# A change to a kernel

A Trainium2 kernel in raw Bass for eight cores. Each change is traced through the code before it is run; then its result is given, and at the end why.

## The inputs

From the reference program:

~~~python
kernel_name = 'mk_recurrent_d1_jaxref_1024_ae3cca'
def setup_inputs(seed: int = 0):
    np.random.seed(seed)
    _w = jnp.asarray
    def _L0_attn_setup():
        import jax, jax.numpy as jnp
        import numpy as np
        B_SZ, L, H, P = (4, 4096, 1024, 1024)
        R_MIN, R_MAX, MAX_PHASE = (0.0, 1.0, 6.28)
        key = jax.random.key(seed)
        ks = jax.random.split(key, 8)
        inputs = jax.random.normal(ks[0], (B_SZ, L, H), dtype=jnp.float32)
        u1 = jax.random.uniform(ks[1], (P,))
        nu = -0.5 * jnp.log(u1 * (R_MAX ** 2 - R_MIN ** 2) + R_MIN ** 2)
        nu_log = jnp.log(nu)
        u2 = jax.random.uniform(ks[2], (P,))
        theta_log = jnp.log(MAX_PHASE * u2)
        B_re = jax.random.normal(ks[3], (P, H)) * jnp.sqrt(0.5 / P)
        B_im = jax.random.normal(ks[4], (P, H)) * jnp.sqrt(0.5 / P)
        C_re = jax.random.normal(ks[5], (H, P)) * jnp.sqrt(1.0 / H)
        C_im = jax.random.normal(ks[6], (H, P)) * jnp.sqrt(1.0 / H)
        D = jax.random.normal(ks[7], (H,))
        diag_lambda = jnp.exp(-jnp.exp(nu_log) + 1j * jnp.exp(theta_log))
        gamma_log = jnp.log(jnp.sqrt(1.0 - jnp.abs(diag_lambda) ** 2))
        return {'inputs': inputs, 'nu_log': nu_log.astype(jnp.float32), 'theta_log': theta_log.astype(jnp.float32), 'B_re': B_re.astype(jnp.float32), 'B_im': B_im.astype(jnp.float32), 'C_re': C_re.astype(jnp.float32), 'C_im': C_im.astype(jnp.float32), 'D': D.astype(jnp.float32), 'gamma_log': gamma_log.astype(jnp.float32)}
    _L0_attn_in = _L0_attn_setup()
    def _L0_ffn_setup():
        import jax, jax.numpy as jnp
        import numpy as np
        HIDDEN = 1024
        INTER = 4096
        key = jax.random.key(seed)
        k1, k2, k3, k4, k5 = jax.random.split(key, 5)
        hidden_states = jax.random.normal(k1, (4, 2048, HIDDEN), dtype=jnp.float32)
        W1 = jax.random.normal(k2, (HIDDEN, INTER), dtype=jnp.float32) * (1.0 / np.sqrt(HIDDEN))
        b1 = jax.random.normal(k3, (INTER,), dtype=jnp.float32) * 0.02
        W2 = jax.random.normal(k4, (INTER, HIDDEN), dtype=jnp.float32) * (1.0 / np.sqrt(INTER))
        b2 = jax.random.normal(k5, (HIDDEN,), dtype=jnp.float32) * 0.02
        return {'hidden_states': hidden_states, 'W1': W1, 'b1': b1, 'W2': W2, 'b2': b2}
    _L0_ffn_in = _L0_ffn_setup()
    _d = {
        "L0_attn_inputs": _L0_attn_in["inputs"],
        "L0_attn_nu_log": _L0_attn_in["nu_log"],
        "L0_attn_theta_log": _L0_attn_in["theta_log"],
        "L0_attn_B_re": _L0_attn_in["B_re"],
        "L0_attn_B_im": _L0_attn_in["B_im"],
        "L0_attn_C_re": _L0_attn_in["C_re"],
        "L0_attn_C_im": _L0_attn_in["C_im"],
        "L0_attn_D": _L0_attn_in["D"],
        "L0_attn_gamma_log": _L0_attn_in["gamma_log"],
        "L0_ffn_W1": _L0_ffn_in["W1"],
        "L0_ffn_b1": _L0_ffn_in["b1"],
        "L0_ffn_W2": _L0_ffn_in["W2"],
        "L0_ffn_b2": _L0_ffn_in["b2"],
    }
    _x0 = _d["L0_attn_inputs"]
    _d["L0_attn_inputs"] = jax.random.normal(jax.random.fold_in(jax.random.key(seed), 1), (8, 8192, 1024), dtype=_x0.dtype)
    del _x0
    return _d
~~~

## The kernel

This version passes the check below.

~~~python
import numpy as np
from contextlib import ExitStack
import concourse.bass as bass
import concourse.mybir as mybir
from concourse.bass_utils import run_bass_kernel_spmd
F32 = mybir.dt.float32
BF16 = mybir.dt.bfloat16
AF = mybir.ActivationFunctionType
ALU = mybir.AluOpType
H = 1024
I = 4096
T = 8192
N = 512
NSTEP = T // N
CH = H // 128
CI = I // 128
TB = N // 128
EPS = 1e-5
PI = float(np.pi)
TWO_PI = float(2 * np.pi)
RND_M = 12582912.0
ORDER = []
for _i in range(4):
    ORDER += [("B", _i), ("W1", 2 * _i), ("W1", 2 * _i + 1)]
ORDER += [("W2", _i) for _i in range(8)] + [("C", _i) for _i in range(4)]
NCH = len(ORDER)
PLACE = {c: i for i, c in enumerate(ORDER)}
RING = 6
KEEP_STEP = [4, 5, 5, 3, 4, 5, 5, 3, 4, 2, 5, 4, 1, 5, 3, 0, 4, 5, 2, 4, 3, 0, 5, 4]
LAST_KEEP = max(KEEP_STEP)
BY_DMA = LAST_KEEP + 1
def is_cast(n):
    return n // NCH <= KEEP_STEP[n % NCH]
def is_kept(n):
    return n // NCH == KEEP_STEP[n % NCH]
CASTS, LOADS, KEEPS = [], [], []
for _n in range(NCH * NSTEP):
    _mine = range(_n % RING, _n + 1, RING)
    CASTS.append(sum(is_cast(j) for j in _mine))
    LOADS.append(sum(not is_cast(j) for j in _mine))
    KEEPS.append(sum(is_kept(j) for j in _mine))
def build_program():
    nc = bass.Bass("TRN2", target_bir_lowering=False)
    x_d = nc.dram_tensor("x", [T, H], F32, kind="ExternalInput")
    w_d = nc.dram_tensor("w", [NCH, 128, 4096], F32, kind="ExternalInput")
    par_d = nc.dram_tensor("par", [128, 56], F32, kind="ExternalInput")
    dv_d = nc.dram_tensor("Dv", [H], F32, kind="ExternalInput")
    b2_d = nc.dram_tensor("b2", [H], F32, kind="ExternalInput")
    out_d = nc.dram_tensor("out", [T, H], F32, kind="ExternalOutput")
    wb_d = nc.dram_tensor("wb", [NCH, 128, 4096], BF16, kind="Internal")
    es = ExitStack()
    def sb(name, shape, dtype):
        return es.enter_context(nc.sbuf_tensor(name, shape, dtype))
    def sem(name):
        return es.enter_context(nc.semaphore(name))
    ring = [sb(f"ring{i}", [128, 4096], BF16) for i in range(RING)]
    cS = sb("cS", [128, CH * N], F32)
    sS = sb("sS", [128, CH * N], F32)
    pq = sb("pq", [128, 4 * N], F32)
    yy = sb("yy", [128, 2 * N], F32)
    xsr = sb("xsr", [128, CH * N], BF16)
    xsi = sb("xsi", [128, CH * N], BF16)
    h1 = sb("h1", [128, CI * N], BF16)
    xt = [sb(f"xt{i}", [128, TB * H], F32) for i in range(2)]
    xn = sb("xn", [128, TB * H], BF16)
    xT = sb("xT", [128, CH * N], BF16)
    gg = sb("gg", [128, TB * 512], F32)
    d_rep = sb("d_rep", [128, H], F32)
    b2_rep = sb("b2_rep", [128, H], F32)
    par = sb("par_s", [128, 56], F32)
    ab = sb("ab", [128, 64], F32)
    st = sb("st", [128, 48], F32)
    carry = sb("carry", [128, 2 * CH], F32)
    lad = sb("lad", [128, 10 * 16], F32)
    tiny8 = sb("tiny8", [128, 8], F32)
    tiny = sb("tiny", [128, 2], F32)
    lnp = sb("lnp", [128, 16], F32)
    gmv = sb("gmv", [128, 8], F32)
    ident = sb("ident", [128, 128], BF16)
    PS = es.enter_context(nc.psum_tensor("PS", [128, 4096], F32))
    def bk(b, n=1):
        return PS[:, b * 512:(b + n) * 512]
    d_par = sem("d_par")
    d_rows = sem("d_rows")
    d_x0 = [sem(f"d_x0_{i}") for i in range(TB)]
    d_x = [sem(f"d_x{i}") for i in range(2)]
    d_cast = [sem(f"d_cast{i}") for i in range(RING)]
    d_w = [sem(f"d_w{i}") for i in range(RING)]
    d_keep = [sem(f"d_keep{i}") for i in range(RING)]
    d_xT = sem("d_xT")
    d_out = sem("d_out")
    d_b0 = sem("d_b0")
    t_bu = sem("t_bu")
    t_w1 = sem("t_w1")
    t_w2c = sem("t_w2c")
    t_w2 = sem("t_w2")
    t_c = sem("t_c")
    t_xT = sem("t_xT")
    a_tab = sem("a_tab")
    a_vv = sem("a_vv")
    a_h1 = sem("a_h1")
    a_sqrt = sem("a_sqrt")
    a_norm = sem("a_norm")
    a_xT = sem("a_xT")
    a_g = sem("a_g")
    v_seq = sem("v_seq")
    v_tab = sem("v_tab")
    v_eps = sem("v_eps")
    v_ln = sem("v_ln")
    v_u = sem("v_u")
    v_xs = sem("v_xs")
    v_f = sem("v_f")
    v_c = sem("v_c")
    v_out = sem("v_out")
    p_id = sem("p_id")
    nu, th, gam, b1 = par[:, 0:8], par[:, 8:16], par[:, 16:24], par[:, 24:56]
    r_tab = ab[:, 0:8]
    gam_t = ab[:, 8:16]
    c512 = ab[:, 16:24]
    sdp = ab[:, 32:48]
    def x_rows(k, tb):
        return bass.AP(x_d.ap().tensor, (k * N + tb * 128) * H, [[H, 128], [1, H]])
    def x_landed(k):
        return d_x[k % 2], 16 * TB * ((k + 1) // 2)
    def out_rows(k, tb, first=0, last=H):
        return bass.AP(out_d.ap().tensor, (k * N + tb * 128) * H + first,
                       [[H, 128], [1, last - first]])
    def consumed(n):
        k, (kind, i) = n // NCH, ORDER[n % NCH]
        if kind == "B":
            return t_bu, 8 * k + 2 * i + 2
        if kind == "W1":
            return t_w1, 32 * k + 4 * i + 4
        if kind == "W2":
            if i % 4 < 3:
                return t_w2c, 6 * k + 3 * (i // 4) + i % 4 + 1
            return t_w2, 8 * k + 4 * (i // 4) + 4
        return t_c, 8 * k + 4 * (i // 2) + 4
    def landed(n):
        if is_cast(n):
            return d_cast[n % RING], 16 * CASTS[n]
        return d_w[n % RING], 16 * LOADS[n]
    def kept(n):
        return d_keep[n % RING], 16 * KEEPS[n]
    def first_kept(n):
        return KEEP_STEP[n % NCH] * NCH + n % NCH
    def sync_program(eng):
        def slot_free(n):
            eng.wait_ge(*consumed(n - RING))
            if is_kept(n - RING):
                eng.wait_ge(*kept(n - RING))
        def keep(n):
            eng.wait_ge(*landed(n))
            eng.dma_start(bass.AP(wb_d.ap().tensor, (n % NCH) * 128 * 4096,
                                  [[4096, 128], [1, 4096]]),
                          ring[n % RING][:, :]).then_inc(d_keep[n % RING], 16)
        for tb in range(TB):
            eng.dma_start(xt[0][:, tb * H:(tb + 1) * H], x_rows(0, tb)).then_inc(d_x0[tb], 16)
        for n in range(NCH * NSTEP):
            k, c = n // NCH, n % NCH
            if not is_cast(n):
                slot_free(n)
                eng.wait_ge(*kept(first_kept(n)))
                eng.dma_start(ring[n % RING][:, :],
                              bass.AP(wb_d.ap().tensor, c * 128 * 4096,
                                      [[4096, 128], [1, 4096]])).then_inc(d_w[n % RING], 16)
            if n >= RING - 1 and is_kept(n - RING + 1):
                keep(n - RING + 1)
            if c == 22 and BY_DMA <= k + 1 < NSTEP:
                eng.wait_ge(t_w1, 32 * (k + 1))
                for tb in range(TB):
                    eng.wait_ge(a_norm, TB * (k + 1) + tb + 1)
                    eng.dma_start_transpose(
                        bass.AP(xT, tb * 128, [[CH * N, 128], [N, CH], [1, 128]]),
                        xn[:, tb * H:(tb + 1) * H]).then_inc(d_xT, 16)
            if c in (6, 7) and k >= 1:
                for tb in (2 * c - 12, 2 * c - 11):
                    eng.wait_ge(v_out, 8 * (k - 1) + 4 + tb + 1)
                    eng.dma_start(out_rows(k - 1, tb), xt[(k - 1) % 2][:, tb * H:(tb + 1) * H]
                                  ).then_inc(d_out, 16)
            if c in (9, 11, 13, 15) and k + 1 < NSTEP:
                if k == 0:
                    eng.wait_ge(*consumed(n - RING))
                else:
                    eng.wait_ge(d_out, 16 * TB * k)
                tb = (c - 9) // 2
                eng.dma_start(xt[(k + 1) % 2][:, tb * H:(tb + 1) * H], x_rows(k + 1, tb)
                              ).then_inc(d_x[(k + 1) % 2], 16)
        k = NSTEP - 1
        for h in range(2):
            for tb in range(TB):
                eng.wait_ge(v_out, 8 * k + 4 * h + tb + 1)
                o = h * 512
                eng.dma_start(out_rows(k, tb, o, o + 512),
                              xt[k % 2][:, tb * H + o:tb * H + o + 512]).then_inc(d_out, 16)
        eng.wait_ge(d_rows, 32)
        eng.wait_ge(d_out, 16 * TB * (NSTEP + 1))
    def gpsimd_program(eng):
        eng.memset(pq[:, 0:128], 1.0).then_inc(p_id, 1)
        eng.wait_ge(p_id, 1)
        eng.affine_select(pq[:, 128:256], pq[:, 0:128], [[1, 128]], ALU.is_equal, 0.0,
                          base=0, channel_multiplier=-1).then_inc(p_id, 1)
        eng.wait_ge(d_x0[1], 16)
        for n in range((LAST_KEEP + 1) * NCH):
            if not is_cast(n):
                continue
            if n >= RING:
                eng.wait_ge(*consumed(n - RING))
                if is_kept(n - RING):
                    eng.wait_ge(*kept(n - RING))
            o = 0
            if n == 0:
                o = 2048
                eng.dma_start(ring[0][:, :o], bass.AP(w_d.ap().tensor, 0, [[4096, 128], [1, o]])
                              ).then_inc(d_b0, 16)
            eng.dma_start(ring[n % RING][:, o:],
                          bass.AP(w_d.ap().tensor, (n % NCH) * 128 * 4096 + o,
                                  [[4096, 128], [1, 4096 - o]])
                          ).then_inc(d_cast[n % RING], 16)
            if n == 12:
                for dst, src in ((d_rep, dv_d), (b2_rep, b2_d)):
                    eng.dma_start(dst[:, :], bass.AP(src.ap().tensor, 0, [[0, 128], [1, H]])
                                  ).then_inc(d_rows, 16)
    def tensor_program(eng):
        def chunk(k, kind, i):
            n = k * NCH + PLACE[(kind, i)]
            eng.wait_ge(*landed(n))
            return ring[n % RING]
        def transposes(k, c):
            b = c % 4 + (4 if k == 0 else 0)
            if c >= 4:
                eng.wait_ge(a_xT, 8 * k + c - 3)
            elif k >= 1:
                eng.wait_ge(v_c, 8 * (k - 1) + c + 1)
            for tb in range(TB):
                inst = eng.matmul(bk(b)[:, tb * 128:(tb + 1) * 128],
                                  xn[:, tb * H + c * 128:tb * H + (c + 1) * 128],
                                  ident[:, :], start=True, stop=True)
            inst.then_inc(t_xT, 1)
        def bu_first():
            eng.wait_ge(d_b0, 16)
            w = ring[0]
            for c in range(4):
                transposes(0, c)
            for kc in range(CH):
                eng.wait_ge(a_xT, kc + 1)
                for comp in range(2):
                    inst = eng.matmul(bk(comp), w[:, comp * 1024 + kc * 128:
                                                  comp * 1024 + kc * 128 + 128],
                                      xT[:, kc * N:(kc + 1) * N],
                                      start=(kc == 0), stop=(kc == CH - 1))
                if kc + 4 < CH:
                    transposes(0, kc + 4)
            inst.then_inc(t_bu, 1)
        def bu(k, i):
            w = chunk(k, "B", i)
            for mi in range(2):
                m = 2 * i + mi
                if k == 0 and m == 0:
                    continue
                if m >= 2:
                    eng.wait_ge(a_vv, 8 * k + m - 1)
                elif k >= 1:
                    eng.wait_ge(v_c, 8 * (k - 1) + 2 * m + 2)
                for comp in range(2):
                    for kc in range(CH):
                        o = mi * 2048 + comp * 1024 + kc * 128
                        inst = eng.matmul(bk(2 * (m % 2) + comp), w[:, o:o + 128],
                                          xT[:, kc * N:(kc + 1) * N],
                                          start=(kc == 0), stop=(kc == CH - 1))
                inst.then_inc(t_bu, 1)
        def w1(k, i):
            w = chunk(k, "W1", i)
            for ml in range(4):
                mi = 4 * i + ml
                if mi >= 4:
                    eng.wait_ge(a_h1, 32 * k + mi - 3)
                elif k >= 1:
                    eng.wait_ge(v_c, 8 * (k - 1) + 4 + mi + 1)
                for kc in range(CH):
                    o = ml * 1024 + kc * 128
                    inst = eng.matmul(bk(4 + mi % 4), w[:, o:o + 128],
                                      xT[:, kc * N:(kc + 1) * N],
                                      start=(kc == 0), stop=(kc == CH - 1))
                inst.then_inc(t_w1, 1)
        def w2(k, i):
            w = chunk(k, "W2", i)
            q = i % 4
            if i < 4:
                eng.wait_ge(a_h1, 32 * k + 8 * q + 8)
            for tb in range(TB):
                for kl in range(8):
                    o = (q * 8 + kl) * N + tb * 128
                    inst = eng.matmul(bk(i - q + tb), h1[:, o:o + 128], w[:, kl * 512:(kl + 1) * 512],
                                      start=(q == 0 and kl == 0), stop=(q == 3 and kl == 7),
                                      skip_group_check=True)
                if q == 3:
                    inst.then_inc(t_w2, 1)
            if q < 3:
                inst.then_inc(t_w2c, 1)
        def cx(k, h):
            w = [chunk(k, "C", 2 * h), chunk(k, "C", 2 * h + 1)]
            for tb in range(TB):
                eng.wait_ge(v_f, 8 * k + 4 * h + tb + 1)
                for comp, xs in ((0, xsr), (1, xsi)):
                    for pc in range(CH):
                        o = pc * N + tb * 128
                        inst = eng.matmul(bk(4 * h + tb), xs[:, o:o + 128],
                                          w[comp][:, pc * 512:(pc + 1) * 512],
                                          start=(comp == 0 and pc == 0),
                                          stop=(comp == 1 and pc == CH - 1))
                inst.then_inc(t_c, 1)
                if h == 1 and tb % 2 == 0 and k + 1 < BY_DMA:
                    eng.wait_ge(a_norm, TB * (k + 2))
                    for c in range(2 * tb, 2 * tb + 4):
                        transposes(k + 1, c)
        eng.wait_ge(v_tab, 1)
        eng.wait_ge(a_norm, TB)
        bu_first()
        for k in range(NSTEP):
            if k < BY_DMA:
                eng.wait_ge(a_xT, 8 * (k + 1))
            else:
                eng.wait_ge(d_xT, 16 * TB * (k + 1 - BY_DMA))
            for i in range(4):
                bu(k, i)
                w1(k, 2 * i)
                w1(k, 2 * i + 1)
            eng.wait_ge(a_vv, 8 * (k + 1))
            for i in range(8):
                w2(k, i)
            eng.wait_ge(v_xs, 8 * (k + 1))
            cx(k, 0)
            cx(k, 1)
    def scalar_program(eng):
        def ln_root(k):
            eng.wait_ge(v_eps, k + TB)
            eng.activation(lnp[:, 8 * (k % 2):8 * (k % 2) + 4], lnp[:, 8 * (k % 2):8 * (k % 2) + 4],
                           AF.Sqrt).then_inc(a_sqrt, 1)
        def norm(k):
            eng.wait_ge(v_ln, k + TB)
            eng.wait_ge(v_u, 8 * k)
            if k <= BY_DMA:
                eng.wait_ge(t_xT, 8 * k)
            else:
                eng.wait_ge(d_xT, 16 * TB * (k - BY_DMA))
            for tb in range(TB):
                o = 8 * (k % 2) + tb
                eng.activation(xn[:, tb * H:(tb + 1) * H], xt[k % 2][:, tb * H:(tb + 1) * H],
                               AF.Identity, scale=lnp[:, o:o + 1], bias=lnp[:, o + 4:o + 5]
                               ).then_inc(a_norm, 1)
        def first_root(tb):
            eng.wait_ge(v_eps, tb + 1)
            eng.activation(lnp[:, tb:tb + 1], lnp[:, tb:tb + 1], AF.Sqrt).then_inc(a_sqrt, 1)
        def first_norm(tb):
            eng.wait_ge(v_ln, tb + 1)
            eng.activation(xn[:, tb * H:(tb + 1) * H], xt[0][:, tb * H:(tb + 1) * H],
                           AF.Identity, scale=lnp[:, tb:tb + 1], bias=lnp[:, tb + 4:tb + 5]
                           ).then_inc(a_norm, 1)
        def evict_xT(k, c):
            eng.wait_ge(t_xT, 8 * k + c + 1)
            eng.activation(xT[:, c * N:(c + 1) * N], bk(c % 4 + (4 if k == 0 else 0)), AF.Identity).then_inc(a_xT, 1)
        def evict_vv(k, m):
            eng.wait_ge(t_bu, 8 * k + m + 1)
            if 8 * k + m >= 4:
                eng.wait_ge(v_u, 8 * k + m - 3)
            v = xn[:, (m % 4) * 2 * N:(m % 4 + 1) * 2 * N]
            eng.activation(v, bk(2 * (m % 2), 2), AF.Identity,
                           scale=gam_t[:, m:m + 1]).then_inc(a_vv, 1)
        def evict_h1(k, mi):
            eng.wait_ge(t_w1, 32 * k + mi + 1)
            eng.activation(h1[:, mi * N:(mi + 1) * N], bk(4 + mi % 4), AF.Relu,
                           bias=b1[:, mi:mi + 1]).then_inc(a_h1, 1)
        def gate(k, h):
            for tb in range(TB):
                eng.wait_ge(v_f, 8 * k + 4 * h + tb + 1)
                g = gg[:, tb * 512:(tb + 1) * 512]
                eng.activation(g, g, AF.Silu).then_inc(a_g, 1)
        eng.dma_start(par[:, :], par_d.ap()).then_inc(d_par, 16)
        eng.wait_ge(d_par, 16)
        eng.activation(nu, nu, AF.Exp).then_inc(a_tab, 1)
        eng.wait_ge(a_tab, 1)
        eng.activation(r_tab, nu, AF.Exp, scale=-1.0).then_inc(a_tab, 1)
        eng.activation(gam_t, gam, AF.Exp).then_inc(a_tab, 1)
        eng.activation(th, th, AF.Exp).then_inc(a_tab, 1)
        first_root(0)
        first_norm(0)
        first_root(1)
        first_root(2)
        first_norm(1)
        first_root(3)
        first_norm(2)
        first_norm(3)
        eng.wait_ge(v_tab, 3)
        eng.activation(lad[:, 8:16], ab[:, 48:56], AF.Sin).then_inc(a_tab, 1)
        eng.activation(lad[:, 0:8], ab[:, 56:64], AF.Sin).then_inc(a_tab, 1)
        for c in range(CH):
            evict_xT(0, c)
        for k in range(NSTEP):
            for i in range(4):
                evict_vv(k, 2 * i)
                evict_vv(k, 2 * i + 1)
                for ml in range(8):
                    evict_h1(k, 8 * i + ml)
            if k + 1 < NSTEP:
                ln_root(k + 1)
                norm(k + 1)
            gate(k, 0)
            gate(k, 1)
            if k + 1 < BY_DMA:
                for c in range(CH):
                    evict_xT(k + 1, c)
    def vector_program(eng):
        count = {}
        def mark(inst, sem_=v_seq):
            count[sem_.name] = count.get(sem_.name, 0) + 1
            inst.then_inc(sem_, 1)
            return sem_, count[sem_.name]
        def view(t, off, dims):
            return bass.AP(t, off, dims)
        def mv(tb):
            return gmv[:, 2 * tb:2 * tb + 2]
        def ln_stats(k):
            eng.wait_ge(*x_landed(k))
            for tb in range(TB):
                for j in range(2):
                    done = mark(eng.bn_stats(st[:, tb * 12 + 6 * j:tb * 12 + 6 * j + 6],
                                             xt[k % 2][:, tb * H + 512 * j:tb * H + 512 * j + 512]))
            o = 8 * (k % 2)
            eng.wait_ge(*done)
            for tb in range(TB):
                agg = mark(eng.bn_aggr(mv(tb), st[:, tb * 12:tb * 12 + 12]))
            eng.wait_ge(*agg)
            mark(eng.tensor_scalar(lnp[:, o:o + 4], view(gmv, 1, [[8, 128], [2, 4]]), EPS, None,
                                   ALU.add), v_eps)
        def ln_finish(k):
            o = 8 * (k % 2)
            eng.wait_ge(a_sqrt, k + TB)
            t = mark(eng.reciprocal(lnp[:, o:o + 4], lnp[:, o:o + 4]))
            eng.wait_ge(*t)
            mark(eng.scalar_tensor_tensor(lnp[:, o + 4:o + 8], view(gmv, 0, [[8, 128], [2, 4]]),
                                          -1.0, lnp[:, o:o + 4], ALU.mult, ALU.mult), v_ln)
        def first_stats(tb):
            eng.wait_ge(d_x0[tb], 16)
            for j in range(2):
                t = mark(eng.bn_stats(st[:, tb * 12 + 6 * j:tb * 12 + 6 * j + 6],
                                      xt[0][:, tb * H + 512 * j:tb * H + 512 * j + 512]))
            eng.wait_ge(*t)
            t = mark(eng.bn_aggr(mv(tb), st[:, tb * 12:tb * 12 + 12]))
            eng.wait_ge(*t)
            mark(eng.tensor_scalar(lnp[:, tb:tb + 1], gmv[:, 2 * tb + 1:2 * tb + 2], EPS, None,
                                   ALU.add), v_eps)
        def first_finish(tb):
            eng.wait_ge(a_sqrt, tb + 1)
            t = mark(eng.reciprocal(lnp[:, tb:tb + 1], lnp[:, tb:tb + 1]))
            eng.wait_ge(*t)
            mark(eng.scalar_tensor_tensor(lnp[:, tb + 4:tb + 5], gmv[:, 2 * tb:2 * tb + 1],
                                          -1.0, lnp[:, tb:tb + 1], ALU.mult, ALU.mult), v_ln)
        def angles():
            wrap = ab[:, 48:56]
            cw = ab[:, 56:64]
            rnd = tiny8[:, :]
            eng.wait_ge(a_tab, 4)
            t = mark(eng.tensor_scalar(rnd, th, 1.0 / TWO_PI, None, ALU.mult))
            eng.wait_ge(*t)
            t = mark(eng.tensor_scalar(rnd, rnd, RND_M, -RND_M, ALU.add, ALU.add))
            eng.wait_ge(*t)
            t = mark(eng.scalar_tensor_tensor(wrap, rnd, -TWO_PI, th, ALU.mult, ALU.add), v_tab)
            eng.wait_ge(*t)
            t = mark(eng.tensor_scalar(cw, wrap, PI / 2, None, ALU.add))
            eng.wait_ge(*t)
            t = mark(eng.tensor_scalar(rnd, cw, 1.0 / TWO_PI, None, ALU.mult))
            eng.wait_ge(*t)
            t = mark(eng.tensor_scalar(rnd, rnd, RND_M, -RND_M, ALU.add, ALU.add))
            eng.wait_ge(*t)
            mark(eng.scalar_tensor_tensor(cw, rnd, -TWO_PI, cw, ALU.mult, ALU.add), v_tab)
        def double(lv, first, rows):
            n = 1 << lv
            def seg(tab, at):
                return view(tab, first * N + at, [[CH * N, 128], [N, rows], [1, n]])
            def each(off):
                return view(lad, lv * 16 + off + first, [[160, 128], [1, rows], [0, n]])
            ta = view(pq, 0, [[4 * N, 128], [n, rows], [1, n]])
            tb_ = view(pq, 2 * N, [[4 * N, 128], [n, rows], [1, n]])
            mark(eng.tensor_tensor(ta, seg(sS, 0), each(8), ALU.mult))
            mark(eng.tensor_tensor(tb_, seg(cS, 0), each(8), ALU.mult))
            t = mark(eng.tensor_tensor(seg(cS, n), seg(cS, 0), each(0), ALU.mult))
            u = mark(eng.tensor_tensor(seg(sS, n), seg(sS, 0), each(0), ALU.mult))
            eng.wait_ge(*t)
            mark(eng.tensor_tensor(seg(cS, n), seg(cS, n), ta, ALU.subtract))
            eng.wait_ge(*u)
            t = mark(eng.tensor_tensor(seg(sS, n), seg(sS, n), tb_, ALU.add))
            eng.wait_ge(*t)
        def tables():
            mark(eng.memset(view(cS, 0, [[CH * N, 128], [N, CH]]), 1.0))
            t = mark(eng.memset(view(sS, 0, [[CH * N, 128], [N, CH]]), 0.0))
            mark(eng.memset(carry[:, :], 0.0))
            eng.wait_ge(a_tab, 6)
            for lv in range(9):
                c, s = lad[:, lv * 16:lv * 16 + 8], lad[:, lv * 16 + 8:lv * 16 + 16]
                o = lv * 16 + 16
                eng.wait_ge(*t)
                mark(eng.tensor_tensor(st[:, 0:8], c, c, ALU.mult))
                mark(eng.tensor_tensor(st[:, 8:16], s, s, ALU.mult))
                t = mark(eng.tensor_tensor(st[:, 16:24], c, s, ALU.mult))
                eng.wait_ge(*t)
                mark(eng.tensor_tensor(lad[:, o:o + 8], st[:, 0:8], st[:, 8:16], ALU.subtract))
                t = mark(eng.tensor_scalar(lad[:, o + 8:o + 16], st[:, 16:24], 2.0, None,
                                           ALU.mult))
            eng.wait_ge(*t)
            for lv in range(6):
                double(lv, 0, CH)
            mark(eng.tensor_copy(c512, lad[:, 144:152]))
            mark(eng.tensor_scalar(view(ab, 32, [[64, 128], [2, 8]]), lad[:, 152:160], -1.0, None,
                                   ALU.mult))
            mark(eng.tensor_copy(view(ab, 33, [[64, 128], [2, 8]]), lad[:, 152:160]))
        def tables_high(first):
            for lv in range(6, 9):
                double(lv, first, 4)
        P1, P2 = pq[:, 0:2 * N], pq[:, 2 * N:4 * N]
        def state(k, m):
            u = (m % 4) * 2 * N
            us = view(xn, u + N, [[TB * H, 128], [-N, 2], [1, N]])
            cc = view(cS, m * N, [[CH * N, 128], [0, 2], [1, N]])
            ss = view(sS, m * N, [[CH * N, 128], [0, 2], [1, N]])
            p1 = view(pq, 0, [[4 * N, 128], [N, 2], [1, N]])
            p2 = view(pq, 2 * N, [[4 * N, 128], [N, 2], [1, N]])
            y3 = view(yy, 0, [[2 * N, 128], [N, 2], [1, N]])
            ys = view(yy, N, [[2 * N, 128], [-N, 2], [1, N]])
            u3 = view(xn, u, [[TB * H, 128], [N, 2], [1, N]])
            eng.wait_ge(a_vv, 8 * k + m + 1)
            mark(eng.tensor_tensor(p1, u3, cc, ALU.mult))
            t = mark(eng.tensor_tensor(p2, us, ss, ALU.mult), v_u)
            eng.wait_ge(*t)
            tr = mark(eng.tensor_tensor(P1[:, 0:N], P1[:, 0:N], P2[:, 0:N], ALU.add))
            ti = mark(eng.tensor_tensor(P1[:, N:], P1[:, N:], P2[:, N:], ALU.subtract))
            for j, t in ((0, tr), (1, ti)):
                w = P1[:, j * N:(j + 1) * N]
                rb, wb = bass.broadcast_tensor_aps(r_tab[:, m:m + 1], w)
                eng.wait_ge(*t)
                y = mark(eng.tensor_tensor_scan(yy[:, j * N:(j + 1) * N], rb, wb,
                                                carry[:, 2 * m + j:2 * m + j + 1],
                                                ALU.mult, ALU.add))
            eng.wait_ge(*y)
            e = view(yy, N - 1, [[2 * N, 128], [N, 2]])
            e_s = view(yy, 2 * N - 1, [[2 * N, 128], [-N, 2]])
            t = mark(eng.tensor_tensor(tiny[:, :], e_s, sdp[:, 2 * m:2 * m + 2], ALU.mult))
            q = mark(eng.tensor_tensor(p1, y3, cc, ALU.mult))
            eng.wait_ge(*t)
            mark(eng.scalar_tensor_tensor(carry[:, 2 * m:2 * m + 2], e, c512[:, m:m + 1], tiny[:, :],
                                          ALU.mult, ALU.add))
            q = mark(eng.tensor_tensor(p2, ys, ss, ALU.mult))
            eng.wait_ge(*q)
            if m == 0 and k >= 1:
                eng.wait_ge(t_c, 8 * k)
            mark(eng.tensor_tensor(xsr[:, m * N:(m + 1) * N], P1[:, 0:N], P2[:, 0:N], ALU.subtract))
            t = mark(eng.scalar_tensor_tensor(xsi[:, m * N:(m + 1) * N], P1[:, N:], -1.0, P2[:, N:],
                                              ALU.mult, ALU.subtract), v_xs)
            eng.wait_ge(*t)
        def skipped(h, tb):
            if h == 1 and tb < 2:
                return yy[:, tb * 512:(tb + 1) * 512]
            b = tb - 2 * h
            return pq[:, b * 512:(b + 1) * 512]
        def skip(k, h, tb):
            o = tb * H + h * 512
            p = 8 * (k % 2) + tb
            d = skipped(h, tb)
            t = mark(eng.tensor_scalar(d, xt[k % 2][:, o:o + 512], lnp[:, p:p + 1],
                                       lnp[:, p + 4:p + 5], ALU.mult, ALU.add))
            eng.wait_ge(*t)
            t = mark(eng.tensor_tensor(d, d, d_rep[:, h * 512:(h + 1) * 512], ALU.mult))
            eng.wait_ge(*t)
        def gate_in(k, h, tb):
            eng.wait_ge(t_w2, 8 * k + 4 * h + tb + 1)
            mark(eng.tensor_tensor(gg[:, tb * 512:(tb + 1) * 512], bk(4 * h + tb),
                                   b2_rep[:, h * 512:(h + 1) * 512], ALU.add), v_f)
        def combine(k, h, tb):
            o = tb * H + h * 512
            x = xt[k % 2][:, o:o + 512]
            d = skipped(h, tb)
            eng.wait_ge(t_c, 8 * k + 4 * h + tb + 1)
            t = mark(eng.tensor_tensor(d, d, bk(4 * h + tb), ALU.add), v_c)
            eng.wait_ge(*t)
            eng.wait_ge(a_g, 8 * k + 4 * h + tb + 1)
            t = mark(eng.tensor_tensor(d, d, gg[:, tb * 512:(tb + 1) * 512], ALU.mult))
            eng.wait_ge(*t)
            t = mark(eng.tensor_tensor(x, x, d, ALU.add), v_out)
            eng.wait_ge(*t)
        eng.wait_ge(p_id, 2)
        mark(eng.tensor_copy(ident[:, :], pq[:, 128:256]), v_tab)
        first_stats(0)
        first_finish(0)
        first_stats(1)
        first_stats(2)
        first_finish(1)
        first_stats(3)
        first_finish(2)
        first_finish(3)
        angles()
        tables()
        for k in range(NSTEP):
            for m in range(CH):
                if k == 0 and m % 4 == 0:
                    tables_high(m)
                state(k, m)
            if k + 1 < NSTEP:
                ln_stats(k + 1)
            if k == 0:
                eng.wait_ge(d_rows, 32)
            for tb in range(TB):
                skip(k, 0, tb)
            for tb in range(2):
                skip(k, 1, tb)
            if k + 1 < NSTEP:
                ln_finish(k + 1)
            for tb in range(TB):
                gate_in(k, 0, tb)
            for tb in range(TB):
                combine(k, 0, tb)
                gate_in(k, 1, tb)
                if tb < 2:
                    skip(k, 1, tb + 2)
            for tb in range(TB):
                combine(k, 1, tb)
    gpsimd_program(nc.gpsimd)
    sync_program(nc.sync)
    scalar_program(nc.scalar)
    vector_program(nc.vector)
    tensor_program(nc.tensor)
    es.close()
    return nc
_CACHED = {}
def lay_out(B_re, B_im, C_re, C_im, W1, W2):
    b = np.stack([B_re, B_im]).reshape(2, 4, 2, 128, 8, 128).transpose(1, 5, 2, 0, 4, 3)
    b = b.reshape(4, 128, 4096)
    w1 = W1.reshape(8, 128, 8, 4, 128).transpose(2, 1, 3, 0, 4).reshape(8, 128, 4096)
    w2 = W2.reshape(4, 8, 128, 2, 512).transpose(3, 0, 2, 1, 4).reshape(8, 128, 4096)
    c = np.stack([C_re, C_im]).reshape(2, 2, 512, 8, 128).transpose(1, 0, 4, 3, 2)
    c = c.reshape(4, 128, 4096)
    of = {"B": b, "W1": w1, "W2": w2, "C": c}
    return np.ascontiguousarray(np.stack([of[kind][i] for kind, i in ORDER]))
def kernel(L0_attn_inputs, L0_attn_nu_log, L0_attn_theta_log, L0_attn_B_re,
           L0_attn_B_im, L0_attn_C_re, L0_attn_C_im, L0_attn_D,
           L0_attn_gamma_log, L0_ffn_W1, L0_ffn_b1, L0_ffn_W2, L0_ffn_b2):
    def f32(a):
        return np.ascontiguousarray(np.asarray(a, dtype=np.float32))
    x = f32(L0_attn_inputs)
    columns = [f32(a).reshape(-1, 128).T for a in
               (L0_attn_nu_log, L0_attn_theta_log, L0_attn_gamma_log, L0_ffn_b1)]
    common = dict(
        w=lay_out(f32(L0_attn_B_re), f32(L0_attn_B_im), f32(L0_attn_C_re),
                  f32(L0_attn_C_im), f32(L0_ffn_W1), f32(L0_ffn_W2)),
        par=np.ascontiguousarray(np.concatenate(columns, axis=1)),
        Dv=f32(L0_attn_D),
        b2=f32(L0_ffn_b2),
    )
    if "nc" not in _CACHED:
        _CACHED["nc"] = build_program()
    nc = _CACHED["nc"]
    in_maps = [dict(x=np.ascontiguousarray(x[c]), **common) for c in range(8)]
    res = run_bass_kernel_spmd(nc, in_maps, core_ids=list(range(8)))
    return np.stack([np.asarray(res.results[c]["out"]) for c in range(8)],
                    axis=0)
~~~

## The check

Each version is built for the chip and then run in the instruction-level simulator with its race detector on. The run must end, and the outputs must be finite and agree with the reference within bounds. A version can fail by a data race, a semaphore race, a deadlock, NaN or inf, wrong values, a read of memory that it has not written, or a refusal by the build. The simulator fills memory that was never written with NaN and refuses most reads of bytes that still belong to an earlier tile. The race detector takes semaphore waits and drains, with what follows from them, as order. Queue order serves between TensorE's matmuls and transposes, except in the row-tile case below; on another engine it does not order a compute instruction's write after an earlier compute instruction's read, whatever the distance. It also counts as data races, when nothing orders them, two engines on one PSUM bank and 32-partition quadrant, reads included; two matmuls from different row tiles of one tiling mode into one bank and quadrant; and two Pool instructions in which different Q7 cores both read or both write the same 16 partitions, the cores being counted from each operand's start partition. A wait on an engine's compute instruction covers its earlier compute instructions. Most reads of SBUF or PSUM bytes last written under another tensor's name are refused, padding included.

## Change 1, to the kernel above

~~~diff
--- before.py
+++ after.py
@@ -191,6 +191,8 @@
             for tb in range(TB):
                 eng.wait_ge(v_out, 8 * k + 4 * h + tb + 1)
                 o = h * 512
+                if (h, tb) == (1, TB - 1):
+                    eng.wait_ge(v_out, 8 * NSTEP + 1)
                 eng.dma_start(out_rows(k, tb, o, o + 512),
                               xt[k % 2][:, tb * H + o:tb * H + o + 512]).then_inc(d_out, 16)
         eng.wait_ge(d_rows, 32)
@@ -298,10 +300,25 @@
                     inst.then_inc(t_w2, 1)
             if q < 3:
                 inst.then_inc(t_w2c, 1)
+        def last_tile(w):
+            for half in range(2):
+                for comp, xs in ((0, xsr), (1, xsi)):
+                    for pc in range(CH):
+                        o = pc * N + (TB - 1) * 128
+                        f = pc * 512 + half * 256
+                        inst = eng.matmul(bk(7)[:, half * 256:half * 256 + 256], xs[:, o:o + 128],
+                                          w[comp][:, f:f + 256],
+                                          start=(comp == 0 and pc == 0),
+                                          stop=(comp == 1 and pc == CH - 1),
+                                          skip_group_check=True)
+                inst.then_inc(t_c, 1)
         def cx(k, h):
             w = [chunk(k, "C", 2 * h), chunk(k, "C", 2 * h + 1)]
             for tb in range(TB):
                 eng.wait_ge(v_f, 8 * k + 4 * h + tb + 1)
+                if (k, h, tb) == (NSTEP - 1, 1, TB - 1):
+                    last_tile(w)
+                    continue
                 for comp, xs in ((0, xsr), (1, xsi)):
                     for pc in range(CH):
                         o = pc * N + tb * 128
@@ -587,6 +604,24 @@
             eng.wait_ge(*t)
             t = mark(eng.tensor_tensor(x, x, d, ALU.add), v_out)
             eng.wait_ge(*t)
+        def last_combine():
+            k, tb = NSTEP - 1, TB - 1
+            d = skipped(1, tb)
+            g = gg[:, tb * 512:(tb + 1) * 512]
+            x = xt[k % 2][:, tb * H + 512:(tb + 1) * H]
+            eng.wait_ge(a_g, 8 * NSTEP)
+            t = mark(eng.tensor_tensor(d, d, g, ALU.mult))
+            eng.wait_ge(*t)
+            t = mark(eng.tensor_tensor(x, x, d, ALU.add))
+            eng.wait_ge(*t)
+            for half in range(2):
+                o = half * 256
+                eng.wait_ge(t_c, 8 * NSTEP + half)
+                t = mark(eng.tensor_tensor(d[:, o:o + 256], g[:, o:o + 256], bk(7)[:, o:o + 256],
+                                           ALU.mult))
+                eng.wait_ge(*t)
+                mark(eng.tensor_tensor(x[:, o:o + 256], x[:, o:o + 256], d[:, o:o + 256], ALU.add),
+                     v_out)
         eng.wait_ge(p_id, 2)
         mark(eng.tensor_copy(ident[:, :], pq[:, 128:256]), v_tab)
         first_stats(0)
@@ -622,7 +657,9 @@
                 if tb < 2:
                     skip(k, 1, tb + 2)
             for tb in range(TB):
-                combine(k, 1, tb)
+                if (k, tb) != (NSTEP - 1, TB - 1):
+                    combine(k, 1, tb)
+        last_combine()
     gpsimd_program(nc.gpsimd)
     sync_program(nc.sync)
     scalar_program(nc.scalar)
~~~

### Trace

1. The diff, hunk by hunk.
- Hunk 1, `sync_program` tail: adds `eng.wait_ge(v_out, 8 * NSTEP + 1)` before the store for h=1, tb=3, which reads `xt[1]` and increments `d_out`.
- Hunk 2, `tensor_program`: new `last_tile(w)`. It writes `bk(7)` in two 256-column halves, reads `xsr`, `xsi` and two ring slots, and increments `t_c` once per half. `cx` calls it at (k, h, tb) = (15, 1, 3) after the `v_f` wait.
- Hunk 3, `vector_program`: new `last_combine()`. It touches `d = skipped(1, 3)`, `gg`, `xt[1]` and `bk(7)`, waits on `a_g` and `t_c`, and increments `v_seq` and `v_out`.
- Hunk 4: `combine(15, 1, 3)` is dropped and `last_combine()` runs after the loop.

2. Numbers. NSTEP = 8192/512 = 16, so 8·NSTEP = 128 and k = 15 uses `xt[1]`. `bk(7)` is `PS[:, 3584:4096]`, one 2 KiB bank. Half 0 is columns 3584..3839 and half 1 is columns 3840..4095. Both lie in bank 7, on all 128 partitions, so all four quadrants.

3. Count of `t_c`. `cx` gives 8 increments per step. Steps 0 to 14 give 120. Step 15 gives 121..124 for h=0 and 125..127 for h=1, tb=0..2. `last_tile` gives 128 after half 0 and 129 after half 1. `last_combine` waits for 128 + half, that is 128 and 129, and both are reached.

4. Other waits on `t_c`. Does the extra increment shift one of them? `state` waits for `8 * k`, at most 120. `combine` now waits for at most 127. `consumed(n)` for a C chunk gives `8 * k + 4 * (i // 2) + 4`, but it is only called as `consumed(n - RING)` with n ≤ 383, so with an argument of at most 377. That is k=15, place 17, a W2 chunk. No wait relies on the old meaning of 128.

5. Count of `v_out`. The `combine` calls now number 128 − 1 = 127. `last_combine` adds 128 and 129. Sync waits for 8·15+4+3+1 = 128, then 129, before the store of columns 3584..4095 of `xt[1]`. A wait on the Vector engine's 129th increment covers the half 0 add and the earlier full add. `d_out` keeps its count: 15·4 + 8 = 68 = TB·17 stores.

6. The `continue` in `cx`. It skips the transposes block, whose condition is `h == 1 and tb % 2 == 0 and k + 1 < BY_DMA`. With tb=3 and k+1 = 16 against BY_DMA = 6 the condition is false, so no wait is removed.

7. Operands of `last_tile`. The stationary operand is `xs[:, pc*512+384 : +128]`, as `pc * N + tb * 128` gave for tb=3. The moving operand is `w[comp][:, pc*512 + half*256 : +256]`, at most 3584+256+256 = 4096, inside the slot. The output is 128 × 256 fp32 in PSUM, inside one bank. The wait `v_f ≥ 128` covers `gate_in(15, 1, 3)`, the last Vector read of bank 7 before the first write.

8. Written-bits. Does half 1's `start=True` spoil half 0? The Trainium skill, "PSUM — Partial Sum Buffer", states that the first matmul of a group clears the bits over the whole bank but leaves the data. Half 0's 16 matmuls precede half 1's in TensorE order, and nothing accumulates into half 0 afterwards. Half 0's sum stays readable, and half 1's first matmul overwrites its own columns.

9. Arithmetic. The old result is x + (d + P)·g. The new code computes `d = d·g`, `x = x + d`, then per half `d = g·P` and `x = x + d`, which gives x + d·g + g·P. These are equal up to fp32 rounding. `skipped(1, 3)` is `pq[:, 512:1024]`, written by `skip(15, 1, 3)` after `combine(15, 0, 1)`, which ends on its own wait. `g` is the Silu output covered by `a_g ≥ 128`, the last increment of `gate(15, 1)`. The PSUM multiply has one PSUM input, which VectorE allows.

10. Neighbours on VectorE inside `last_combine`. The first multiply and add are each followed by `eng.wait_ge(*t)`, so the overwrite of `d[:, 0:256]` comes after the add that read `d`. The half 0 add carries no wait after it. The next instruction writes `d[:, 256:512]` and reads `g` and PSUM, which are disjoint from `x[:, 0:256]` and `d[:, 0:256]`. Its wait then covers the half 0 add as an earlier Vector instruction. No SBUF hazard arises here.

11. Bank 7 between the two engines. What does TensorE do after `inst.then_inc(t_c, 1)` raises 128? The loop `for half in range(2)` goes straight to half 1 and issues 16 matmuls into `bk(7)[:, 256:512]`. `last_tile` contains no wait at all. Meanwhile VectorE passes `eng.wait_ge(t_c, 8 * NSTEP + half)` at 128 and reads `bk(7)[:, 0:256]`. That wait puts the read after half 0's matmuls only.

12. Does anything order the read against half 1's matmuls? Read after them would need `t_c ≥ 129` before the read. The earlier Vector waits are `a_g ≥ 128`, which follows from `v_f ≥ 128` and hence from `t_w2`, and `t_c ≥ 127`. None reaches 129. Read before them would need TensorE to pass a wait from which the read's completion follows, such as one on a Vector semaphore raised by that read or by a later Vector compute instruction. The read increments only `v_seq`, which TensorE never waits on, and TensorE's last wait, `v_f ≥ 128`, predates it. The two accesses are unordered.

13. Do disjoint columns make this safe? The Trainium skill, "PSUM — Partial Sum Buffer", states that two engines on one bank and quadrant collide whether or not the columns overlap, and that the guard must go by bank and quadrant, not by address. The check counts the same pairing as a data race. The Vector read of half 0 and the TensorE writes of half 1 share bank 7 on all four quadrants.

14. Build and deadlock. No buffer or semaphore is added. Two groups write one bank in sequence, with `skip_group_check=True`, so no group check refuses them. Every new wait value (129 on `v_out`, 128 on `a_g`, 128 and 129 on `t_c`) is reached without a cycle, since TensorE waits on nothing produced by `last_combine`.

15. Weighing. Counts, values, written-bits and SBUF ordering all close. The one open fault is the missing order between the Vector read of `bk(7)[:, 0:256]` and the matmuls into `bk(7)[:, 256:512]`, absent on every schedule. The forecast is a PSUM bank conflict reported as a data race in the last tile of step 15.

Verdict before the run: it fails with a data race (chance of passing: 4 in 100).

### Result

The version failed with a data race.

~~~text
PsumBankConflict: PSUM bank conflict (core 0): DVE READ(PS) and the earlier PE WRITE(PS) both use PSUM bank 7, partitions 0-31, and nothing orders them: the earlier instruction is PE instruction #12496 and engine DVE is only synchronized with PE instructions through #12480.
Prior Instruction I-22159 :  PE Matmult out=[dt.float32@PS_set+3840:[[4096, 128], [1, 256]]] in=[dt.bfloat16@ring5_set+3840:[[4096, 128], [1, 256]], dt.bfloat16@xsi_set+3968:[[4096, 128], [1, 128]]] start_tensor_calc=False stop_tensor_calc=True tile_size=(128, 128) tile_position=(0, 0)  update:S[t_c]++1
Current Instruction I-8334 : DVE TensorTensor out=[dt.float32@pq_set+512:[[2048, 128], [1, 256]]] in=[dt.float32@gg_set+1536:[[2048, 128], [1, 256]], dt.float32@PS_set+3584:[[4096, 128], [1, 256]]] op=AluOpType.mult  update:S[v_seq]++1
~~~

## Trying a fix

Steps 11 to 13 found this fault: PE #12496 ends half 1 (`PS` column 3840), while DVE, reading half 0 from column 3584, is synchronized only through #12480. Half 1 needs another bank; bank 0 is free, since `v_f` at 128 follows `combine(15, 0, 0)`.

~~~diff
--- before.py
+++ after.py
@@ -307,5 +307,5 @@
                         o = pc * N + (TB - 1) * 128
                         f = pc * 512 + half * 256
-                        inst = eng.matmul(bk(7)[:, half * 256:half * 256 + 256], xs[:, o:o + 128],
+                        inst = eng.matmul(bk(7 - 7 * half)[:, half * 256:half * 256 + 256], xs[:, o:o + 128],
                                           w[comp][:, f:f + 256],
                                           start=(comp == 0 and pc == 0),
@@ -618,5 +618,5 @@
                 o = half * 256
                 eng.wait_ge(t_c, 8 * NSTEP + half)
-                t = mark(eng.tensor_tensor(d[:, o:o + 256], g[:, o:o + 256], bk(7)[:, o:o + 256],
+                t = mark(eng.tensor_tensor(d[:, o:o + 256], g[:, o:o + 256], bk(7 - 7 * half)[:, o:o + 256],
                                            ALU.mult))
                 eng.wait_ge(*t)
~~~

Half 0 stays in bank 7, which TensorE does not touch again, and half 1 goes to bank 0, read only after `t_c` reaches 129. The new risk is an earlier reader of bank 0: Vector's last one precedes `gate_in(15, 1, 3)`, whose `v_f` count TensorE has awaited, and no next step transposes into it. Semaphore counts and buffers are unchanged, so a pass is very likely. Chance of passing: 95 in 100.

The patched version passed the check.

The run confirms that separate banks for the halves close the conflict and that the wait on `v_f`, already there, is order enough for bank 0; the patched version was not run on a chip. The patch cures the fault: the half 0 read can still overlap half 1's matmuls, and no part of the change is given up. Banks 1 to 3 would serve too, as `combine(15, 0, 3)` also precedes `gate_in(15, 1, 3)`.

## Why change 1 failed

The rule is that two engines may not use one PSUM bank and 32-partition quadrant unordered, even on different columns. It stands in the check's description and in the Trainium skill, "PSUM — Partial Sum Buffer"; they agree. Before the change, `combine` waited on `t_c` after the last matmul of the whole bank.

By the same page, a chip would raise `PSUM_COLLISION` where the accesses overlap in time, with mostly wrong reads (not run).

The trace in hindsight. Steps 11 to 13 decided it, and they hold. The patched version keeps the counts, arithmetic and SBUF ordering of steps 3, 5, 9 and 10, which settles them for the simulator. Step 8 stays untested by a finished run, since the patched version no longer puts the two halves in one bank. Step 14 rested on the unprinted meaning of `skip_group_check=True`; the first version, with both groups in bank 7, was built and failed only by the data race, so the build did not refuse them. The trace named no second fault, and the runs showed none.

To carry over. When a matmul output is split into parts so that another engine can read the first part early, check whether the parts share a PSUM bank and quadrant. If they do, the read must be ordered against the matmuls of the later parts as well, or the parts need different banks or quadrants.
